# A change to a kernel

A Trainium2 kernel in raw Bass for eight cores. Each change is traced through the code before it is run; then its result is given, and at the end why.

## The inputs

From the reference program:

~~~python
kernel_name = 'mk_vit_tower_d2_tok_img256_r4_ace20c'
~~~

The reference program's inputs, by name, type and shape, before any split over the cores:

~~~text
x: float32 [16, 64, 128, 64]
L0_tok_W: float32 [64, 1152]
L0_attn_w_qkv: float32 [64, 192]
L0_attn_b_qkv: float32 [192]
L0_attn_w_proj: float32 [64, 64]
L0_attn_b_proj: float32 [64]
L0_ffn_gate_w: float32 [64, 16]
L0_ffn_gate_b: float32 [16]
L0_ffn_w1: float32 [16, 64, 128]
L0_ffn_b1: float32 [16, 128]
L0_ffn_w2: float32 [16, 128, 64]
L0_ffn_b2: float32 [16, 64]
L0_ffn_gamma: float32 [64]
L0_ffn_beta: float32 [64]
L1_attn_w_qkv: float32 [192, 64]
L1_attn_w_proj: float32 [64, 64]
L1_attn_b_proj: float32 [64]
L1_ffn_W_fx: float32 [64, 512]
L1_ffn_b_fx: float32 [512]
L1_ffn_W_x: float32 [64, 512]
L1_ffn_b_x: float32 [512]
L1_ffn_W_slice: float32 [64, 64]
L1_ffn_b_slice: float32 [64]
L1_ffn_W_q: float32 [64, 64]
L1_ffn_W_k: float32 [64, 64]
L1_ffn_W_v: float32 [64, 64]
L1_ffn_W_out: float32 [512, 64]
L1_ffn_b_out: float32 [64]
L1_ffn_temperature: float32 [1, 8, 1, 1]
~~~

## The kernel

This version passes the check below. Parts that the changes do not touch are left out, as marked.

~~~python
from contextlib import ExitStack
import numpy as np
import concourse.bass as bass
from concourse import mybir
ALU = mybir.AluOpType
ACT = mybir.ActivationFunctionType
AX = mybir.AxisListType
F32 = mybir.dt.float32
BF16 = mybir.dt.bfloat16
BF = np.dtype("bfloat16")
EPS = 1e-5
CORES = 8
NB = 2
P = 128
C = 64
T = 1024
NT = T // P
EPS_ROW = 96
ROOT_C = 8.0
FOLD = 7
FOLDS = -(-C // FOLD)
class Misc:
    def __init__(self, bank):
        self.bank, self.free = bank, None
    def take(self, pe):
        if self.free is not None:
            pe.wait_ge(*self.free)
def wide(v):
    return v.unsqueeze(2).broadcast_to([P, v.shape[1], C])
def dve_centre(dve, x, xc, xsq, sums, squares, sem, at, stages=range(5)):
# ... lines 31 to 44 left out
def pool_rstd(pool, rstd, squares, mhalf, sem):
    pool.tensor_tensor(rstd, squares, mhalf, ALU.pow).then_inc(sem, 1)
class Norm:
    def __init__(self, nc, ctx):
        def sb(n, shape, dt=F32):
            return ctx.enter_context(nc.sbuf_tensor(f"norm_{n}", shape, dt))
        def sem(n):
            return ctx.enter_context(nc.semaphore(f"norm_{n}"))
# ... lines 53 to 65 left out
    def pool_consts(self, pool):
        pool.memset(self.mhalf[:], -0.5).then_inc(self.consts_set, 1)
        for i in range(2):
            pool.memset(self.xn[i][:, :, C:C + 1], 1.0).then_inc(self.consts_set, 1)
        pool.memset(self.x12[:], 0.0).then_inc(self.consts_set, 1)
        pool.wait_ge(self.consts_set, 4)
    def dve_ln(self, dve, n, half, stages, h):
        s = slice(4 * half, 4 * half + 4)
        dve_centre(dve, h, self.xc[:, s], self.xsq[:, s], self.stat[:, 0, s], self.stat[:, 1, s], self.ln_step[half],
                   5 * n, stages)
    def pool_ln(self, pool, n, half):
        s = slice(4 * half, 4 * half + 4)
        pool.wait_ge(self.ln_step[half], 5 * n + 5)
        pool_rstd(pool, self.stat[:, 2, s], self.stat[:, 1, s], self.mhalf[:], self.rstd_done)
    def dve_scale(self, dve, n, half, xn):
        s = slice(4 * half, 4 * half + 4)
        dve.wait_ge(self.rstd_done, 2 * n + half + 1)
        dve.scalar_tensor_tensor(out=xn, in0=self.xc[:, s], scalar=ROOT_C, in1=wide(self.stat[:, 2, s]), op0=ALU.mult,
                                 op1=ALU.mult).then_inc(self.xn_done, 1)
    def split_source(self, n, k):
        return self.xn[n % 2][:, :, 0:C] if k < 2 else self.xn[n % 2][:, :, 1:C + 1]
    def act_x1(self, act, n, k):
        xn = self.split_source(n, k)
        act.wait_ge(self.xn_done, 2 * n + 2)
        if k:
            act.wait_ge(self.t_ready, 2 * k)
        act.activation(self.x12[:, :, 0, :], xn, ACT.Copy).then_inc(self.x1_done, 1)
        act.activation(self.x13[:, :, 0, :], xn, ACT.Copy).then_inc(self.x1_done, 1)
    def pool_split(self, pool, n, k):
        xn = self.split_source(n, k)
        pool.wait_ge(self.x1_done, 2 * k + 2)
        pool.tensor_tensor(self.x12[:, :, 1, :], xn, self.x12[:, :, 0, :], ALU.subtract).then_inc(self.split_done, 1)
        pool.tensor_tensor(self.rest[:], xn, self.x12[:, :, 0, :], ALU.subtract).then_inc(self.split_done, 1)
        pool.wait_ge(self.split_done, 3 * k + 2)
        pool.tensor_tensor(self.x13[:, :, 1, :], self.rest[:], self.x12[:, :, 1, :], ALU.subtract)\
            .then_inc(self.split_done, 1)
    def pe_turn(self, pe, k, misc, identb, which):
        x = (self.x12, self.x13)[which]
        pe.wait_ge(self.split_done, 3 * k + 2 + which)
        misc.take(pe)
        out = misc.bank[:].bitcast(BF16).rearrange("p (t q) -> p t q", t=NT)
        for t in range(NT):
            r = pe.transpose(out[:, t], x[:, t].rearrange("p k c -> p (k c)"), identb)
        r.then_inc(self.t_ready, 1)
        misc.free = (self.t_kept, 2 * k + which + 1)
    def act_keep(self, act, n, k, misc, which):
        xt = (self.xt12, self.xt13)[which][n % 2]
        act.wait_ge(self.t_ready, 2 * k + which + 1)
        act.activation(xt[:], misc.bank[:].bitcast(BF16).rearrange("p (t q) -> p t q", t=NT), ACT.Copy)\
           .then_inc(self.t_kept, 1)
def split3(eng, src, parts, rest, sem, at):
    eng.tensor_copy(parts[0], src).then_inc(sem, 1)
    eng.wait_ge(sem, at + 1)
    eng.tensor_tensor(rest, src, parts[0], ALU.subtract).then_inc(sem, 1)
    eng.wait_ge(sem, at + 2)
    eng.tensor_copy(parts[1], rest).then_inc(sem, 1)
    eng.wait_ge(sem, at + 3)
    eng.tensor_tensor(rest, rest, parts[1], ALU.subtract).then_inc(sem, 1)
    eng.wait_ge(sem, at + 4)
    eng.tensor_copy(parts[2], rest).then_inc(sem, 1)
    eng.wait_ge(sem, at + 5)
class Phase:
    def __init__(self, sync, gpsimd, scalar, tensor, vector, **ends):
        self.sync, self.gpsimd, self.scalar, self.tensor, self.vector = sync, gpsimd, scalar, tensor, vector
        self.ends = ends
def embed_phase(nc, ctx, mem, banks, norm, H, io):
    xs, ab, w18, dft, mw, ii = mem["xs"], mem["ab"], mem["w18"], mem["dft"], mem["mw"], mem["ii"]
    fold = banks[:, 6, :].rearrange("p (o k) -> p o k", o=C)
    halves = banks[:, 0:2, :].rearrange("p h (n v) -> p h n v", n=8)
    idle = banks[:, 5, :]
    both = banks[:, 2:4, :].rearrange("p h (b a c) -> p h b a c", b=NB, a=4)
    def sem(n):
        return ctx.enter_context(nc.semaphore(f"tok_{n}"))
    s_const, folded, mw_done = sem("const"), sem("folded"), sem("mw_done")
    x_loaded = [[sem(f"x_loaded{i}_{nh}") for nh in range(2)] for i in range(NB)]
    ab_ready, ab_kept, both_ready, h_done = sem("ab_ready"), sem("ab_kept"), sem("both_ready"), sem("h_done")
    def sync(sp):
        def step(what, b, arg):
            if what == "load":
                if b == 0:
                    sp.dma_start(w18[:], io["w18"]).then_inc(s_const, 16)
                    sp.dma_start(dft[:], io["dft"]).then_inc(s_const, 16)
                    sp.dma_start(ii[:], io["ii"]).then_inc(s_const, 16)
                for nh, rows in enumerate((slice(0, 9), slice(9, 17))):
                    sp.dma_start(xs[b][:, rows], io["x"][b][:, rows]).then_inc(x_loaded[b][nh], 16)
        return step
    def tensor(pe):
        def keep_warm(n):
            zeros = norm.x12[:].rearrange("p t k c -> p (t k c)")
            for _ in range(n):
                pe.matmul(idle, zeros[:, 0:P], zeros[:, 0:512], start=True, stop=True)
        def step(what, b, arg):
            if what == "load" and b == 0:
                pe.wait_ge(norm.consts_set, 4)
                keep_warm(WARM_UP[0])
                pe.wait_ge(s_const, 48)
                for th in range(2):
                    for g in range(FOLDS):
                        o0, o1 = FOLD * g, min(FOLD * (g + 1), C)
                        r = pe.matmul(fold[64 * th:64 * th + 64, o0:o1].rearrange("p o k -> p (o k)"), w18[:, g, :],
                                      dft[:, th, 0:8 * (o1 - o0)], start=True, stop=True, skip_group_check=True)
                r.then_inc(folded, 1)
                keep_warm(WARM_UP[1])
                pe.wait_ge(mw_done, 1)
            elif what == "halves":
                nh = arg
                pe.wait_ge(x_loaded[b][nh], 16)
                if b:
                    pe.wait_ge(ab_kept, 2 * b + nh - 1)
                for j in range(4):
                    for k in range(2):
                        r = pe.matmul(halves[64 * k:64 * k + 64, nh].rearrange("p n v -> p (n v)"), mw[:, k, j, :],
                                      xs[b][:, 8 * nh + k:8 * nh + k + 8, j, :],
                                      start=(j == 0), stop=(j == 3), skip_group_check=True)
                r.then_inc(ab_ready, 1)
                if b == 0 and nh == 0:
                    keep_warm(WARM_UP[2])
            elif what == "join":
                pe.wait_ge(ab_kept, 2 * b + 2)
                for half in range(2):
                    if b:
                        pe.wait_ge(h_done, 2 * b - 1 + half)
                    for a in range(4):
                        t = 4 * half + a
                        r = pe.matmul(both[:, half, b, a, :], ab[:, 8 * t:8 * t + 8, :].rearrange("p v n -> p (v n)"),
                                      ii[:], start=True, stop=True)
                    r.then_inc(both_ready, 1)
        return step
    def scalar(act):
        def step(what, b, arg):
            if what == "halves":
                nh = arg
                act.wait_ge(ab_ready, 2 * b + nh + 1)
                if b:
                    act.wait_ge(both_ready, 2 * b)
                act.activation(ab[:, :, 8 * nh:8 * nh + 8].rearrange("p v n -> p n v"), halves[:, nh], ACT.Copy)\
                   .then_inc(ab_kept, 1)
        return step
    def vector(dve):
        def step(what, b, arg):
            if what == "load" and b == 0:
                dve.wait_ge(folded, 1)
                dve.tensor_copy(mw[:].rearrange("p k j o -> p o (k j)"), fold).then_inc(mw_done, 1)
            elif what == "join":
                for half in range(2):
                    s = slice(4 * half, 4 * half + 4)
                    dve.wait_ge(both_ready, 2 * b + half + 1)
                    dve.tensor_copy(H[:, b, s], both[:, half, b]).then_inc(h_done, 1)
        return step
    return Phase(sync=sync, gpsimd=lambda pool: lambda *a: None, scalar=scalar, tensor=tensor, vector=vector,
                 h_done=h_done,
                 banks_read=[(ab_kept, 2 * NB), (h_done, 2 * NB), (mw_done, 1)])
class AttentionPlan:
    GH = 4
    QT = 4
    def __init__(self, heads, hd, causal, early, parts, steps, free):
        self.heads, self.hd, self.causal = heads, hd, causal
        self.R = 6 * hd + 3
        self.PACK = 2 if self.R <= 64 else 1
        self.units = [(b, h0, qh) for b in range(NB) for qh in range(2) for h0 in range(0, heads, self.GH)]
        self.U = len(self.units) // NB
        self.at = [(k, kt) for k, (_, _, qh) in enumerate(self.units) for kt in range(4 * qh + 4 if causal else NT)]
        self.STEPS = len(self.at) // NB
        self.maxima = [[(qt, kh, j, 128 * (qt % 4 + 1) if causal and kh == qt // 4 else 512)
                        for kh in range(2) if not (causal and kh > qh)
                        for qt in range(4 * qh, 4 * qh + 4) for j in range(self.GH)]
                       for _, _, qh in self.units]
        self.before = [sum(len(m) for m in self.maxima[:k]) for k in range(len(self.units) + 1)]
        listed = [(k, m) for k in range(len(self.units)) for m in range(len(self.maxima[k]))]
        self.first = [listed[early * i // parts:early * (i + 1) // parts] for i in range(parts)]
        self.first_ends = {k: next(i for i in range(parts) if early * (i + 1) // parts >= end)
                           for k, end in enumerate(self.before[1:]) if end <= early}
        self.early = early
        self.bank = [free[n % len(free)] if n < early else 3 + (n - early) % 3 for n in range(len(listed))]
        self.bank_before = [max((i for i in range(n) if self.bank[i] == self.bank[n]), default=None)
                            for n in range(len(listed))]
        ends = [early + sum(steps[:g + 1]) for g in range(len(steps))]
        self.found = [listed[end - n:end] for n, end in zip(steps, ends)]
        self.found_by = {k: g for g, here in enumerate(self.found) for k, _ in here}
    def width(self, g):
        k, kt = self.at[g]
        qh = self.units[k][2]
        q0 = max(P * kt, 512 * qh) if self.causal else 512 * qh
        return q0, 512 * (qh + 1) - q0, self.causal and kt >= 4 * qh
    def last(self, g):
        return g + 1 == len(self.at) or self.at[g + 1][0] != self.at[g][0]
    def granules(self, g, part, of):
        here = self.found[g]
        return here[int(len(here) * part / of + 0.5):int(len(here) * (part + 1) / of + 0.5)]
    def ended(self, g):
        return [k for k, last in self.found_by.items() if last == g]
def attention_phase(nc, ctx, mem, banks, misc, norm, H, name, plan, item, io, h_ready, earlier, banks_free):
    heads, hd, causal = plan.heads, plan.hd, plan.causal
    GH, R, PACK, QT, U, STEPS = plan.GH, plan.R, plan.PACK, plan.QT, plan.U, plan.STEPS
    units, maxima, width = plan.units, plan.maxima, plan.width
    SCALE = float(hd) ** -0.5
    PROBS = mem["probs"].shape[1] // GH
    SCORES = 3
    scores_t = banks[:, 0:SCORES, :]
    out_t = banks[:, 6, :]
    short = misc.bank
    opening = [misc, Misc(banks[:, 4, :]) if item == 0 else misc]
    EXPAND = item == 0
    EX_BANKS = (5, 6, 4)
    def expanded_here(b, half):
        return EXPAND and b == 0 and half == 0
    def way(b, half):
        return misc if b else opening[half]
# ... lines 274 to 279 left out
    def sb(n, shape, dt=F32):
        return ctx.enter_context(nc.sbuf_tensor(f"{name}_{n}", shape, dt))
    def sem(n):
        return ctx.enter_context(nc.semaphore(f"{name}_{n}"))
# ... lines 284 to 293 left out
    SR = 6 * hd if PACK == 2 else R
    stack = nc.dram_tensor(f"{name}_stack", [NB, 2, 2, SR, heads, T // 2], BF16, kind="Internal").ap()
# ... lines 296 to 305 left out
    o_ready, den_done, y_done = sem("o_ready"), sem("den_done"), sem("y_done")
    yt_ready, yt_kept, proj_ready, h_done = sem("yt_ready"), sem("yt_kept"), sem("proj_ready"), sem("h_done")
    loads = [(wqk, "wqk"), (wv, "wv"), (wp, "wp"), (bqk, "bqk"), (bv, "bv"), (bp, "bp")]
    if item == 0:
        loads += [(ident, "ident"), (identb, "identb"), (mask, "mask")]
    NCONST = 16 * len(loads)
    def sync(sp):
        def fetch(b, half):
            wait_stored(sp, b, half)
            if b == 0 and half == (1 if EXPAND else 0):
                if PACK == 2:
                    sp.wait_ge(s_zero, 4)
                else:
                    sp.wait_ge(s_fill, 32 * NB)
            for a in range(PACK):
                q_rows = stack[b, half, 0].rearrange("r (t a) x -> a r t x", a=PACK)[a]
                k_rows = stack[b, half, 1].rearrange("r (t a) x -> a r t x", a=PACK)[a]
                sp.dma_start(qs[b][64 * a:64 * a + SR, half], q_rows).then_inc(stack_read[b][half], 16)
                sp.dma_start(ks[b][64 * a:64 * a + SR, half, 0:heads].rearrange("p (t a) x -> p t a x", a=PACK)[:, :, a],
                             k_rows).then_inc(stack_read[b][half], 16)
        def send_rows(k):
            b, h0, qh = units[k]
            sp.wait_ge(mrow_kept, k + 1)
            for a in range(PACK):
                r0, t0, n = 64 * a + 6 * hd, h0 // PACK, GH // PACK
                sp.dma_start(qs[b][r0:r0 + 3, qh, t0:t0 + n], mrows[3 * QT * n * a:3 * QT * n * (a + 1), :])\
                  .then_inc(mrow_loaded, 16)
        def step(what, b, arg):
            if what == "loads":
                for dst, key in loads:
                    sp.dma_start(dst[:], io[key]).then_inc(s_const, 16)
                if EXPAND:
                    sp.dma_start(pickq[:], io["pickq"]).then_inc(s_pick, 16)
                    sp.dma_start(ones3[:], io["ones3"]).then_inc(s_pick, 16)
                for side in range(0 if PACK == 2 else 2):
                    for i in range(NB):
                        sp.dma_start(stack[i, :, side, 6 * hd:R].rearrange("f r h x -> f (r h) x"),
                                     io["mfill"][side].rearrange("r h (f x) -> f (r h) x", f=2)).then_inc(s_fill, 16)
            elif what == "fill":
                sp.wait_ge(s_zero, 4)
                for i in range(NB):
                    for half in range(2):
                        if not expanded_here(i, half):
                            for a in range(PACK):
                                rows = ks[i][64 * a + SR:64 * a + R, half].rearrange("p (t a) x -> p a t x", a=PACK)
                                sp.dma_start(rows[:, a], io["mfill"][1][:, 0:heads // PACK, 0:T // 2])\
                                  .then_inc(s_fill, 16)
            elif what == "stack":
                for side in range(1 if POOL_STORES else 2):
                    store(sp, b, arg, side, stack_written[arg])
            elif what == "fetch":
                fetch(b, arg)
            elif what == "rows":
                send_rows(arg)
            elif what == "do":
                for k in plan.ended(b * STEPS + arg - 2):
                    send_rows(k)
            elif what == "end":
                sp.wait_ge(mrow_loaded, 16 * PACK * U * NB)
        return step
    POOL_STORES = item == 0
    def store(eng, b, half, side, written):
        src = parts[64 * side:64 * side + 64, :, 512 * half:512 * half + 512]
        rows = stack[b, half, side, 0:6 * hd].rearrange("(g d) h t -> (d h) g t", d=hd)
        eng.wait_ge(parted[half], 4 * b + 4)
        if side == 0:
            groups = (src[:, 0:1].broadcast_to([64, 3, 512]), src[:, 1:2].broadcast_to([64, 2, 512]), src[:, 2:3])
        else:
            groups = (src[:, 0:3], src[:, 0:2], src[:, 0:1])
        for at, group in zip((slice(0, 3), slice(3, 5), slice(5, 6)), groups):
            eng.dma_start(rows[:, at], group).then_inc(written, 16)
    def wait_stored(eng, b, half):
        if expanded_here(b, half):
            eng.wait_ge(ex_ready, heads)
            return
        if POOL_STORES:
            stored = b + 1 - (1 if expanded_here(0, half) else 0)
            eng.wait_ge(keys_written[half], 48 * stored)
            eng.wait_ge(stack_written[half], 48 * stored)
        else:
            eng.wait_ge(stack_written[half], 96 * (b + 1))
    def expand_plan(u):
        return [(side, t) for t in (2 * u, 2 * u + 1) for side in (1, 0)]
    def split_qk(eng, b, half):
        s, at = slice(512 * half, 512 * half + 512), 4 * b
        eng.wait_ge(qk_kept, 4 * b + 2 * half + 2)
        eng.tensor_tensor(parts[:, 1, s], qk32[:, s], parts[:, 0, s], ALU.subtract).then_inc(parted[half], 1)
        eng.tensor_tensor(rest[:, s], qk32[:, s], parts[:, 0, s], ALU.subtract).then_inc(parted[half], 1)
        eng.wait_ge(parted[half], at + 2)
        eng.tensor_tensor(parts[:, 2, s], rest[:, s], parts[:, 1, s], ALU.subtract).then_inc(parted[half], 2)
    def gpsimd(pool):
        def step(what, b, arg):
            if what == "ln" and 4 in arg[1]:
                norm.pool_ln(pool, item + b, arg[0])
            elif what == "stack" and POOL_STORES:
                store(pool, b, arg, 1, keys_written[arg])
            elif what == "parts" and arg[1] == "pool":
                split_qk(pool, b, arg[0])
            elif what == "consts":
                if PACK == 2:
                    for i in range(2):
                        pool.memset(qs[i][:].bitcast(F32), 0.0).then_inc(s_zero, 1)
                        pool.memset(ks[i][:].bitcast(F32), 0.0).then_inc(s_zero, 1)
        return step
    def scalar(act_e):
        def maxima_rows(k):
            act_e.wait_ge(mrow_ready, k + 1)
            if k:
                act_e.wait_ge(mrow_loaded, 16 * PACK * k)
            act_e.activation(mrows[:], short[:].bitcast(BF16)[0:GH * 3 * QT, 0:P], ACT.Copy).then_inc(mrow_kept, 1)
        def keep_out(g):
            k = plan.at[g][0]
            act_e.wait_ge(pv_done, g + 1)
            if k:
                act_e.wait_ge(o_ready, k)
            act_e.activation(ot[:], out_t, ACT.Copy).then_inc(ot_kept, 1)
        def exponentials(g, heads_here):
            w, slot = width(g)[1], g % PROBS
            if g >= PROBS:
                act_e.wait_ge(pv_done, g + 1 - PROBS)
            for j in heads_here:
                n = GH * g + j
                act_e.wait_ge(st_ready, n + 1)
                act_e.activation(probs[:, GH * slot + j, 0:w], scores_t[:, n % SCORES, 0:w], ACT.Exp,
                                 scale=SCALE).then_inc(exp_done, 1)
        def step(what, b, arg):
            if what == "xt":
                act_e.wait_ge(xt_ready, 2 * b + arg + 1)
                src = way(b, arg).bank[:, 0:2 * P].rearrange("p (a c) -> p a c", a=2)
                act_e.activation(xt[:, 2 * arg:2 * arg + 2], src, ACT.Copy).then_inc(xt_kept, 1)
            elif what == "qk":
                if b:
                    act_e.wait_ge(parted[arg], 4 * b)
                    wait_stored(act_e, b - 1, arg)
                if b == 0:
                    act_e.wait_ge(s_const, NCONST)
                act_e.wait_ge(qk_ready, 2 * b + arg + 1)
                src = way(b, arg).bank[:].rearrange("p (e a c) -> p a e c", e=2, a=2)
                half = slice(512 * arg, 512 * arg + 512)
                dst = qk32[:, half].rearrange("p (a e c) -> p a e c", a=2, e=2)
                top = parts[:, 0, half].rearrange("p (a e c) -> p a e c", a=2, e=2)
                act_e.activation(dst, src, ACT.Identity, bias=bqk[:, 0:1]).then_inc(qk_kept, 1)
                act_e.activation(top, src, ACT.Identity, bias=bqk[:, 0:1]).then_inc(qk_kept, 1)
            elif what == "expand":
                for i, (side, t) in enumerate(expand_plan(arg)):
                    if side:
                        act_e.wait_ge(s_pick, 32)
                        act_e.wait_ge(s_zero, 4)
                        act_e.wait_ge(ex_ready, 4 * arg + i + 1)
                        act_e.activation(ks[0][0:C, 0, 2 * t], banks[0:C, EX_BANKS[(4 * arg + i) % 3], :], ACT.Identity,
                                         bias=ones3[0:C, 0:1]).then_inc(ex_act, 1)
                    elif t % 2 == 0:
                        act_e.wait_ge(ex_ready, 4 * arg + i + 1)
                        act_e.activation(qs[0][:, 0, t], banks[:, EX_BANKS[(4 * arg + i) % 3], :], ACT.Copy)\
                             .then_inc(ex_act, 1)
            elif what == "rows":
                maxima_rows(arg)
            elif what == "do":
                exponentials(b * STEPS + arg, range(GH - 1))
            elif what == "and":
                g = b * STEPS + arg
                exponentials(g, range(GH - 1, GH))
                for k in plan.ended(g - 2):
                    maxima_rows(k)
                if g and plan.last(g - 1):
                    keep_out(g - 1)
            elif what == "finish":
                keep_out(NB * STEPS - 1)
            elif what == "yt":
                act_e.wait_ge(yt_ready, b + 1)
                act_e.activation(yt[:], short[:].rearrange("p (a c) -> p a c", a=4), ACT.Copy).then_inc(yt_kept, 1)
        return step
    def tensor(pe):
        K = P if PACK == 2 else R
# ... lines 480 to 506 left out
        def maxima_rows(k):
            pe.wait_ge(mpath, 5 * k + 5)
            misc.take(pe)
            pe.transpose(short[:].bitcast(BF16)[0:GH * 3 * QT, 0:P], mparts_all[:], identb[:]).then_inc(mrow_ready, 1)
            misc.free = (mrow_kept, k + 1)
# ... lines 512 to 539 left out
        def find(g, part):
            for granule in plan.granules(g, part, 4):
                maximum(*granule)
# ... lines 543 to 638 left out
    def vector(dve):
        def maximum(k, m):
            qt, kh, j, w = maxima[k][m]
            n = plan.before[k] + m
            dve.wait_ge(max_ready, n + 1)
            dve.tensor_reduce(mxp[:, k % 4, j, qt % QT, kh:kh + 1], banks[:, plan.bank[n], 0:w], AX.X, ALU.max)\
               .then_inc(max_done, 1)
# ... lines 646 to 664 left out
        def step(what, b, arg):
# ... lines 666 to 693 left out
            elif what == "expand":
                for i, (side, t) in enumerate(expand_plan(arg)):
# ... lines 696 to 701 left out
                    elif t % 2:
                        dve.wait_ge(ex_ready, 4 * arg + i + 1)
                        dve.tensor_copy(qs[0][:, 0, t], banks[:, EX_BANKS[(4 * arg + i) % 3], :]).then_inc(ex_dve, 1)
            elif what == "v_add":
                dve.wait_ge(v_ready, b + 1)
# ... lines 707 to 741 left out
            elif what == "proj":
                dve.wait_ge(proj_ready, b + 1)
                dve.wait_ge(bias_added, b + 1)
                dve.tensor_tensor(h, h, short[:].rearrange("p (t c) -> p t c", t=NT), ALU.add).then_inc(h_done, 1)
        return step
    return Phase(sync=sync, gpsimd=gpsimd, scalar=scalar, tensor=tensor, vector=vector, h_done=h_done,
                 exp_done=exp_done, exp_total=GH * STEPS * NB, ot_kept=ot_kept, ot_total=U * NB, max_done=max_done,
                 max_total=plan.before[-1], pv_done=pv_done, pv_total=STEPS * NB)
def moe_phase(nc, ctx, mem, banks, misc, norm, H, item, io, h_ready, banks_free):
    E = 16
    ENDS, PAIRS, NTOP = 32, 16, 22
# ... lines 753 to 763 left out
    def sem(n):
        return ctx.enter_context(nc.semaphore(f"moe_{n}"))
    def adds(p):
        return p - p // 8
# ... lines 768 to 773 left out
    mo_ready, y_done, h_done = sem("mo_ready"), sem("y_done"), sem("h_done")
# ... lines 775 to 777 left out
    NCONST = 16 * len(small)
    def sync(sp):
        def step(what, b, arg):
            if what == "loads":
                sp.wait_ge(*mem["free"])
                for dst, key in small:
                    sp.dma_start(dst[:], io[key]).then_inc(s_const, 16)
                sp.dma_start(w1f[:], io["w1"]).then_inc(s_w1, 16)
                sp.dma_start(w2[:], io["w2"]).then_inc(s_w2, 16)
                sp.dma_start(sel[:], io["sel"]).then_inc(s_w2, 16)
        return step
    def gpsimd(pool):
        def add_pair(b, p):
            if p % 8:
                half = p // 8
                pool.wait_ge(yw_done, b * PAIRS + p + 1)
                if adds(p) > 1 or b:
                    pool.wait_ge(pair_added, b * 14 + adds(p) - 1)
                pool.tensor_tensor(yt[:, half, :], yt[:, half, :], yw[:, p % 2, :], ALU.add).then_inc(pair_added, 1)
        def step(what, b, arg):
            if what == "weights":
                pool.wait_ge(s_w1, 16)
                e4 = slice(4 * arg, 4 * arg + 4)
                split3(pool, w1f[:, e4], [w1p[k][:, e4] for k in range(3)], w1r[:, e4], w1_split, 6 * arg)
                pool.tensor_copy(w1p[2][64:128, e4], w1p[0][64:128, e4]).then_inc(w1_split, 1)
                pool.wait_ge(w1_split, 6 * arg + 6)
            elif what == "ln" and 4 in arg[1]:
                norm.pool_ln(pool, item + b, arg[0])
            elif what == "yln":
                pool.wait_ge(y_step, 5 * (2 * b + arg) + 5)
                s = slice(4 * arg, 4 * arg + 4)
                pool_rstd(pool, ystat[:, 2, s], ystat[:, 1, s], norm.mhalf[:], yrstd_done)
            elif what == "x1":
                norm.pool_split(pool, item + b, b)
            elif what == "and" and arg % 2:
                if arg > 1:
                    add_pair(b, arg // 2 - 1)
                elif b:
                    add_pair(b - 1, PAIRS - 1)
            elif what == "finish":
                add_pair(NB - 1, PAIRS - 1)
        return step
    def scalar(a):
        def step(what, b, arg):
            if what == "x1":
                norm.act_x1(a, item + b, b)
            elif what in ("turn0", "turn1"):
                norm.act_keep(a, item + b, b, misc, int(what[-1]))
            elif what == "top2":
                a.wait_ge(top_step, NTOP * b + 13)
                a.activation(top[:, 5, :], top[:, 4, :], ACT.Exp).then_inc(exp_ready, 1)
            elif what == "gt":
                a.wait_ge(gt_ready, b + 1)
                a.activation(gt[b][:], short[:].bitcast(BF16)[:, 0:512].rearrange("p (t q) -> p t q", t=4),
                             ACT.Copy).then_inc(gt_kept, 1)
            elif what == "do":
                s, n = arg, b * ENDS + arg
                if n == 0:
                    a.wait_ge(s_const, NCONST)
                a.wait_ge(z_ready, n + 1)
                if n >= 4:
                    a.wait_ge(yb_ready, b * PAIRS + (s // 2 - 1))
                a.activation(hs[:, s % 4, :], zb[:, s % 2, :], ACT.Relu, bias=b1[:, s % E:s % E + 1])\
                 .then_inc(relu_done, 1)
            elif what == "and":
                s = arg
                if s % 2:
                    p, m = s // 2, b * PAIRS + s // 2
                    a.wait_ge(w_ready, m + 1)
                    if m >= 2:
                        a.wait_ge(yw_done, m - 1)
                    a.activation(ws[:, p % 2, :], wb, ACT.Copy).then_inc(w_kept, 1)
        return step
    def tensor(pe):
        def second(b, p):
            n = b * PAIRS + p
            pe.wait_ge(relu_done, b * ENDS + (2 * p + 2))
            if n >= 2:
                pe.wait_ge(yw_done, n - 1)
            for k in range(2):
                r = pe.matmul(yb[64 * k:64 * k + 64, p % 2, :], w2[:, 2 * p % E + k, :], hs[:, (2 * p + k) % 4, :],
                              start=True, stop=True, skip_group_check=True)
            r.then_inc(yb_ready, 1)
# ... lines 861 to 926 left out
    def vector(dve):
        def e16(v):
            return v.unsqueeze(2).broadcast_to([P, NT, E])
        def top_wait(b, k, r):
            r.then_inc(top_step, 1)
            dve.wait_ge(top_step, NTOP * b + (k + 1))
        def largest(b, at, src, k):
            revs = rev[:].unsqueeze(1).broadcast_to([P, NT, E])
            top_wait(b, at, dve.tensor_reduce(top[:, k, :], src[:], AX.X, ALU.max))
            top_wait(b, at + 1, dve.tensor_tensor(tmp[:], src[:], e16(top[:, k, :]), ALU.is_equal))
            top_wait(b, at + 2, dve.tensor_tensor(tmp[:], tmp[:], revs, ALU.mult))
            top_wait(b, at + 3, dve.tensor_reduce(top[:, 2 + k, :], tmp[:], AX.X, ALU.max))
            top_wait(b, at + 4, dve.tensor_tensor(hit[k][:], revs, e16(top[:, 2 + k, :]), ALU.is_equal))
        def weigh_pair(b, p):
            n, half = b * PAIRS + p, p // 8
            dve.wait_ge(yb_ready, n + 1)
            dve.wait_ge(w_kept, n + 1)
            if p % 8 == 0:
                if b:
                    dve.wait_ge(mo_ready, 2 * b - 1 + half)
                dve.tensor_tensor(yt[:, half, :], yb[:, p % 2, :], ws[:, p % 2, :], ALU.mult).then_inc(yw_done, 1)
            else:
                if b or adds(max(p - 2, 0)):
                    dve.wait_ge(pair_added, b * 14 + adds(max(p - 2, 0)))
                dve.tensor_tensor(yw[:, p % 2, :], yb[:, p % 2, :], ws[:, p % 2, :], ALU.mult).then_inc(yw_done, 1)
        def step(what, b, arg):
# ... lines 953 to 999 left out
            elif what in ("joined0", "joined1"):
                half = int(what[-1])
                dve.wait_ge(mo_ready, 2 * b + half + 1)
                if b:
                    dve.wait_ge(h_done, 2 * b - 1 + half)
                s = slice(4 * half, 4 * half + 4)
                dve.tensor_tensor(y[:, s], mo, norm.xn[b][:, s, 0:C], ALU.add).then_inc(y_done, 1)
# ... lines 1007 to 1010 left out
            elif what == "yscale":
# ... lines 1012 to 1021 left out
                dve.wait_ge(yn, 3 * n + 3)
                dve.tensor_tensor(H[:, b, s], H[:, b, s], y[:, s], ALU.add).then_inc(h_done, 1)
            elif what == "and" and arg % 2:
                if arg > 1:
# ... lines 1026 to 1034 left out
def slice_phase(nc, ctx, mem, banks, misc, norm, H, item, io, out, h_ready, mem_free, xn_free, maxima_done,
                attention_done, xt_free):
    G, NH = 64, 8
    HG = NH * G
    NPE, NDVE, NACT = 6, 9, 7
    LAG = 3
# ... lines 1041 to 1046 left out
    (mx, ls, es, rs, wn, wt, xw, rn, st, qt, wqk, vo, sa, sx, at, zz, ot, res) = (
        mem[n] for n in "mx ls es rs wn wt xw rn st qt wqk vo sa sx at zz ot res".split())
    ident, identb = mem["ident"], mem["identb"]
    def sem(n):
        return ctx.enter_context(nc.semaphore(f"sl_{n}"))
# ... lines 1052 to 1065 left out
    NCONST = 16 * len(loads)
    def flat(x):
        return x.rearrange("p h g -> p (h g)")
    def by_head(x):
        return x.rearrange("p (h g) -> p h g", h=NH)
    def by_pair(x):
        return x.rearrange("p (k a g) -> p k a g", a=2, g=G)
    def sync(sp):
        def step(what, b, arg):
            if what == "loads":
                sp.wait_ge(*mem_free)
                for dst, key in loads:
                    sp.dma_start(dst[:], io[key]).then_inc(s_const, 16)
            elif what == "add_h":
                for half in range(2):
                    sp.wait_ge(h_added, 2 * b + half + 1)
                    t4 = slice(4 * half, 4 * half + 4)
                    sp.dma_start(out[b].rearrange("(t p) c -> p t c", p=P)[:, t4], res[b][:, t4])\
                      .then_inc(out_written, 16)
            elif what == "finish":
                sp.wait_ge(out_written, 32 * NB)
        return step
    def gpsimd(pool):
        def weigh(n):
            pool.wait_ge(summed, 2 * n + 2)
            if n >= 4:
                pool.wait_ge(wt_ready, n - 3)
            pool.tensor_tensor(by_head(wn[:, n % 4, :]), by_head(es[:, n % 2, :]),
                               rs[:, n % 2, 1, :].unsqueeze(2).broadcast_to([P, NH, G]), ALU.mult).then_inc(wn_ready, 1)
        def step(what, b, arg):
            if what == "loads":
                pool.wait_ge(*mem_free)
                for k, rows in enumerate((xw[:], vo[:])):
                    pool.memset(rows, 0.0).then_inc(zeroed, 1)
                    pool.wait_ge(zeroed, k + 1)
                pool.memset(xw[EPS_ROW:EPS_ROW + 1], 1.0).then_inc(zeroed, 1)
                pool.wait_ge(zeroed, 3)
                for i in range(2):
                    pool.memset(vo[C * i:C * i + C, :, i, C:C + 1], 1.0).then_inc(zeroed, 1)
                    pool.wait_ge(zeroed, 4 + i)
            elif what == "fold_x":
                pool.wait_ge(s_const, NCONST)
                others = wxt[0:C].rearrange("p h (s c) -> p (h s) c", s=2)[:, :, 0:C - 1]
                pool.tensor_tensor(others, others, wx0[:].unsqueeze(2).broadcast_to([C, 2 * NH, C - 1]),
                                   ALU.subtract).then_inc(less_first, 1)
                pool.wait_ge(less_first, 1)
            elif what == "weights":
                pool.wait_ge(ready_step, 3)
                split3(pool, wxs[:], [w[:] for w in wsp], wxr[:], w_split, 0)
                pool.tensor_copy(wsp[2][64:128], wsp[0][64:128]).then_inc(w_split, 1)
                pool.wait_ge(w_split, 6)
            elif what == "bias":
                if b == 0:
                    pool.wait_ge(s_const, NCONST)
                    for done in attention_done:
                        pool.wait_ge(*done)
                pool.wait_ge(*h_ready(b))
                pool.tensor_tensor(res[b][:], H[:, b], bo[:].unsqueeze(1).broadcast_to([P, NT, C]), ALU.add)\
                    .then_inc(res_done, 1)
            elif what == "ln" and 4 in arg[1]:
                norm.pool_ln(pool, item + b, arg[0])
            elif what == "x1":
                norm.pool_split(pool, item + b, 2 + b)
            elif what == "do" and arg % 2:
                if b or arg > 1:
                    weigh(b * NT + arg // 2 - 1)
            elif what == "tail":
                weigh(NB * NT - 1)
        return step
    def scalar(a):
        def keep(b, t, bank=wtp):
            n = b * NT + t
            a.wait_ge(wt_ready, n + 1)
            a.activation(wt[b][:, :, P * t:P * t + P], bank.rearrange("p (k q) -> p k q", k=4), ACT.Copy)\
             .then_inc(wt_kept, 1)
        def step(what, b, arg):
            n = NACT * b
            if what == "x1":
                norm.act_x1(a, item + b, 2 + b)
            elif what in ("turn0", "turn1"):
                a.wait_ge(*xt_free)
                norm.act_keep(a, item + b, 2 + b, misc, int(what[-1]))
            elif what == "sums":
                a.wait_ge(zeroed, 5)
                a.wait_ge(xw_ready, b + 1)
                a.activation(xw[0:C + 1], xwp[0:C + 1, :], ACT.Copy).then_inc(xw_kept, 1)
            elif what == "qk":
                a.wait_ge(pe_result, NPE * b + 2)
                a.activation(flat(qt[:]), mb[:, 0:HG // 2], ACT.Copy).then_inc(act_result, 2)
            elif what == "v_out":
                a.wait_ge(pe_result, NPE * b + 3)
                for i in range(2):
                    s = slice(C * i, C * i + C)
                    a.activation(vo[s, :, i, 0:C], otp[s, 0:256].rearrange("p (k c) -> p k c", k=4), ACT.Copy)\
                     .then_inc(act_result, 1)
            elif what == "exps":
                a.wait_ge(dve_result, NDVE * b + 6)
                a.activation(sa[:], sa[:], ACT.Exp, scale=float(C) ** -0.5).then_inc(act_result, 1)
            elif what == "turn_p":
                a.wait_ge(pe_result, NPE * b + 5)
                a.activation(flat(at[:]), ma[:, 0:256], ACT.Copy).then_inc(act_result, 2)
            elif what == "spread_out":
                for half, side in enumerate(sides):
                    a.wait_ge(spread_ready, 2 * b + half + 1)
                    a.activation(ot[side], otp[side, :], ACT.Copy).then_inc(ot_kept, 1)
            elif what == "do":
                t = arg // 2
                n = b * NT + t
                if arg % 2 == 0:
                    if n >= 2:
                        a.wait_ge(wn_ready, n - 1)
                    a.wait_ge(centred, 2 * n + 2)
                    a.activation(es[:, t % 2, :], ls[:, t % 2, :], ACT.Exp).then_inc(es_ready, 1)
                elif t >= LAG:
                    keep(b, t - LAG)
                elif b:
                    keep(b - 1, NT - LAG + t)
            elif what == "turns":
                for t in range(NT - LAG, NT):
                    keep(b, t, last_turns[t - NT + LAG])
        return step
    def tensor(pe):
        def keep_warm(n):
            pe.wait_ge(wt_kept, NB * NT)
            for _ in range(n):
                pe.matmul(lg[:, 0, :], identb[:], wsp[0][:], start=True, stop=True)
# ... lines 1192 to 1331 left out
        def sums(n):
            dve.wait_ge(es_ready, n + 1)
            dve.tensor_reduce(rs[:, n % 2, 0, :], by_head(es[:, n % 2, :]), AX.X, ALU.add).then_inc(summed, 1)
            dve.wait_ge(summed, 2 * n + 1)
            dve.reciprocal(rs[:, n % 2, 1, :], rs[:, n % 2, 0, :]).then_inc(summed, 1)
# ... lines 1337 to 1408 left out
def tower_order():
    order = []
    def put(phase, b, *steps):
        for s in steps:
            what, arg = s if isinstance(s, tuple) else (s, None)
            order.append((phase, what, b, arg))
    def do(phase, b, first, end):
        for g in range(first, end):
            put(phase, b, ("do", g), *(() if phase == "slice" else (("and", g),)))
# ... lines 1418 to 1431 left out
    put("tok", 1, "join")
    put("attn0", 0, ("rows", 0))
    put("moe", 0, "loads")
    put("attn0", 0, ("expand", 1), "bias", ("max0", 16), ("max0", 17), ("max0", 18), ("max0", 19), ("max0", 20),
# ... lines 1436 to 1594 left out
    put("attn1", 1, ("qk", 0))
    put("attn1", 0, ("max0", 38), ("max0", 39), ("rows", 0))
    put("attn1", 1, ("parts", (0, "dve")))
    do("moe", 1, 31, 32)
# ... lines 1599 to 1646 left out
    do("slice", 0, 4, 6)
    do("attn1", 1, 15, 16)
    do("slice", 0, 6, 7)
    put("attn1", 1, ("sec", 0), "finish", ("sec", 1))
    do("slice", 0, 7, 8)
    put("attn1", 1, "yt")
    do("slice", 0, 8, 10)
    put("attn1", 1, "proj")
    put("slice", 1, ("ln", (0, (0,))), ("ln", (0, (1,))), ("ln", (1, (0,))), ("ln", (1, (1,))), ("ln", (0, (2,))),
        ("ln", (0, (3,))), ("ln", (0, (4,))), ("ln", (1, (2,))), ("ln", (1, (3,))), ("ln", (1, (4,))), "scale",
        "x1")
    do("slice", 0, 10, 13)
    put("slice", 0, "bias")
    put("slice", 1, "turn0")
    do("slice", 0, 13, 14)
    put("slice", 1, "turn1", "bias")
    do("slice", 0, 14, 16)
    do("slice", 1, 0, 5)
    put("slice", 0, "sums")
    do("slice", 1, 5, 7)
    put("slice", 0, "means")
    do("slice", 1, 7, 9)
    put("slice", 0, "qk", "v_out")
    do("slice", 1, 9, 11)
    put("slice", 0, "scores", "exps")
    do("slice", 1, 11, 13)
    put("slice", 0, "turn_p")
    do("slice", 1, 13, 16)
    put("slice", 0, "outputs", "spread_out")
    put("slice", 1, "tail")
    put("slice", 0, "add_h")
    put("slice", 1, "sums", "means", "turns", "qk", "v_out", "scores", "exps", "turn_p", "outputs", "spread_out",
        "add_h", "finish")
    put("attn0", 0, "end")
    put("attn1", 0, "end")
    return order
WARM_UP = (6, 6, 2)
FOUND0 = (12, 7, 16, 4, 0, 2, 3, 9, 6, 4, 5, 0, 0, 10, 4, 0, 4, 7, 6, 6, 2, 6, 3, 2, 6, 3, 4, 7, 2, 4, 3, 0, 5,
          5, 7, 0, 0, 0, 0, 0, 0, 0, 0, 0, 0, 0, 0, 0)
FOUND1 = (3, 0, 1, 2, 6, 3, 1, 5, 1, 3, 5, 9, 5, 4, 2, 6, 4, 6, 3, 4, 3, 0, 0, 0, 0, 0, 0, 0, 0, 0, 0, 0)
PLAN0 = AttentionPlan(8, 8, True, early=28, parts=28, steps=FOUND0, free=(4, 5, 6))
PLAN1 = AttentionPlan(4, 16, False, early=52, parts=52, steps=FOUND1, free=(4, 5))
def room(tensors, names=None):
    words = 0
    for name, kept in tensors.items():
        if names is None or name in names:
            for t in kept if isinstance(kept, list) else [kept]:
                words += int(np.prod(t.shape[1:])) * mybir.dt.size(t.dtype) // 4 + 8
    return words
def vit_tower_kernel(nc, io, out):
    with ExitStack() as ctx:
        def sb(n, shape, dt=F32, scope=ctx):
            return scope.enter_context(nc.sbuf_tensor(n, shape, dt))
        H = sb("h", [P, NB, NT, C])
        banks = ctx.enter_context(nc.psum_tensor("banks", [P, 8, 512], F32))
        misc = Misc(banks[:, 7, :])
        norm = Norm(nc, ctx)
        ident, identb = sb("ident", [P, P]), sb("identb", [P, P], BF16)
        with ExitStack() as scope:
            tok = dict(xs=[sb(f"tok_x{i}", [P, 17, 4, C], scope=scope) for i in range(2)],
                       ab=sb("tok_ab", [P, C, 16], scope=scope),
                       w18=sb("tok_w18", [18 * FOLD, FOLDS, C], scope=scope),
                       dft=sb("tok_dft", [18 * FOLD, 2, 8 * FOLD], scope=scope),
                       mw=sb("tok_mw", [P, 2, 4, C], scope=scope), ii=sb("tok_ii", [P, C], scope=scope))
        E = 16
        with ExitStack() as scope:
            def msb(n, shape, dt=F32):
                return sb("moe_" + n, shape, dt, scope)
            moe = dict(identb=identb)
            with ExitStack() as first:
                moe["w1f"], moe["w1r"] = sb("moe_w1f", [P, E, P], scope=first), sb("moe_w1r", [P, E, P], scope=first)
            for n, shape in (("hs", [P, 4, 512]), ("yw", [P, 2, 512]), ("yt", [P, 2, 512])):
                moe[n] = msb(n, shape)
# ... lines 1720 to 1731 left out
        G, NH = 64, 8
        HG = NH * G
# ... lines 1734 to 1765 left out
        def ends(phase, *pairs):
            return [(phase.ends[name], phase.ends[total]) for name, total in pairs]
        phases = {}
        p0 = phases["tok"] = embed_phase(nc, ctx, tok, banks, norm, H, io["tok"])
        p1 = phases["attn0"] = attention_phase(
            nc, ctx, attn, banks, misc, norm, H, "attn0", PLAN0, 0, io["attn0"],
            lambda b, half: (p0.ends["h_done"], 2 * b + half + 1), None, p0.ends["banks_read"])
        moe["free"] = (p0.ends["h_done"], 2 * NB)
        p2 = phases["moe"] = moe_phase(
            nc, ctx, moe, banks, misc, norm, H, 2, io["moe"], lambda b: (p1.ends["h_done"], b + 1),
            ends(p1, ("exp_done", "exp_total"), ("ot_kept", "ot_total")))
        p3 = phases["attn1"] = attention_phase(
            nc, ctx, attn, banks, misc, norm, H, "attn1", PLAN1, 4, io["attn1"],
            lambda b, half: (p2.ends["h_done"], 2 * b + half + 1), (p1.ends["h_done"], NB),
            ends(p2, ("relu_done", "relu_total"), ("yw_done", "yw_total"), ("w_kept", "yw_total")))
        phases["slice"] = slice_phase(
            nc, ctx, sl, banks, misc, norm, H, 6, io["slice"], out, lambda b: (p3.ends["h_done"], b + 1),
            (p2.ends["h_done"], 2 * NB), (p2.ends["y_done"], 2 * NB), (p3.ends["max_done"], p3.ends["max_total"]),
            ends(p3, ("pv_done", "pv_total"), ("exp_done", "exp_total"), ("ot_kept", "ot_total")), (p2.ends["z_ready"], p2.ends["relu_total"]))
        order = tower_order()
        block = ctx.enter_context(nc.Block())
        @block.sync
        def _(sp):
            steps = {name: phase.sync(sp) for name, phase in phases.items()}
            for name, what, b, arg in order:
                steps[name](what, b, arg)
        @block.gpsimd
        def _(pool):
            norm.pool_consts(pool)
            steps = {name: phase.gpsimd(pool) for name, phase in phases.items()}
            for name, what, b, arg in order:
                steps[name](what, b, arg)
        @block.scalar
        def _(act):
            steps = {name: phase.scalar(act) for name, phase in phases.items()}
            for name, what, b, arg in order:
                steps[name](what, b, arg)
        @block.tensor
        def _(pe):
            steps = {name: phase.tensor(pe) for name, phase in phases.items()}
            for name, what, b, arg in order:
                steps[name](what, b, arg)
        @block.vector
        def _(dve):
            steps = {name: phase.vector(dve) for name, phase in phases.items()}
            for name, what, b, arg in order:
                steps[name](what, b, arg)
def _rows(v, n=128):
    return np.broadcast_to(v, (n, v.shape[0]))
def _padded(w, rows=128):
    out = np.zeros((rows, w.shape[1]), np.float32)
    out[:w.shape[0]] = w
    return out
def _twice_on_diagonal(w):
    out = np.zeros((128, 128), np.float32)
    out[:64, :64] = w
    out[64:, 64:] = w
    return out
def _tok_arrays(x, W):
    B = x.shape[0]
# ... lines 1826 to 1838 left out
def _attn_arrays(w_qkv, b_qkv, w_proj, b_proj, heads, hd):
    C = 64
    def by_channel(w):
        return w.reshape(w.shape[0], heads, hd).transpose(0, 2, 1).reshape(w.shape[0], C)
# ... lines 1843 to 1854 left out
    if hd == 8:
        for side, groups in enumerate(((0, 0, 0, 1, 1, 2), (0, 1, 2, 0, 1, 0))):
            for g, k in enumerate(groups):
                for h in range(heads):
                    for d in range(hd):
# ... lines 1860 to 1893 left out
def kernel(**inputs):
# ... lines 1895 to 1897 left out
    def group(prefix, names):
        return [a[prefix + n] for n in names.split()]
# ... lines 1900 to 1905 left out
        slice=_slice_arrays(*group("L1_ffn_", "W_fx b_fx W_x b_x W_slice b_slice W_q W_k W_v W_out b_out "
                                   "temperature")))
    nc = bacc.Bacc("TRN2", target_bir_lowering=False, num_devices=CORES)
    shared, io = {}, {}
    for phase, named in phases.items():
        io[phase] = {}
        for n, v in named.items():
            shape = v.shape if (phase, n) != ("tok", "x") else (v.shape[0] // CORES,) + v.shape[1:]
            shared[f"{phase}_{n}_dram"] = np.ascontiguousarray(v)
            io[phase][n] = nc.dram_tensor(f"{phase}_{n}_dram", shape, mybir.dt.from_np(v.dtype),
                                          kind="ExternalInput").ap()
    out = nc.dram_tensor("out_dram", (2, 1024, 64), F32, kind="ExternalOutput").ap()
    vit_tower_kernel(nc, io, out)
    x = shared.pop("tok_x_dram")
    maps = [dict(shared, tok_x_dram=x[2 * c:2 * c + 2]) for c in range(CORES)]
# ... lines 1921 to 1923 left out
~~~

## The check

Each version is built for the chip and then run in the instruction-level simulator with its race detector on. The run must end, and the outputs must be finite and agree with the reference within bounds. A version can fail by a data race, a semaphore race, a deadlock, NaN or inf, wrong values, a read of memory that it has not written, or a refusal by the build. The simulator fills memory that was never written with NaN and refuses most reads of bytes that still belong to an earlier tile.

## Change 1, to the kernel above

~~~diff
--- before.py
+++ after.py
@@ -131,14 +131,18 @@
 def embed_phase(nc, ctx, mem, banks, norm, H, io):
     xs, ab, w18, dft, mw, ii = mem["xs"], mem["ab"], mem["w18"], mem["dft"], mem["mw"], mem["ii"]
     fold = banks[:, 6, :].rearrange("p (o k) -> p o k", o=C)
-    halves = banks[:, 0:2, :].rearrange("p h (n v) -> p h n v", n=8)
     idle = banks[:, 5, :]
     both = banks[:, 2:4, :].rearrange("p h (b a c) -> p h b a c", b=NB, a=4)
     def sem(n):
         return ctx.enter_context(nc.semaphore(f"tok_{n}"))
     s_const, folded, mw_done = sem("const"), sem("folded"), sem("mw_done")
-    x_loaded = [[sem(f"x_loaded{i}_{nh}") for nh in range(2)] for i in range(NB)]
+    x_loaded = [[sem(f"x_loaded{i}_{n}") for n in range(PIECES[i])] for i in range(NB)]
     ab_ready, ab_kept, both_ready, h_done = sem("ab_ready"), sem("ab_kept"), sem("both_ready"), sem("h_done")
+    def pieces(b, nh):
+        n = PIECES[b] // 2
+        return [(n * nh + i, 16 // PIECES[b]) for i in range(n)]
+    def through(b, nh):
+        return sum(PIECES[:b]) + PIECES[b] // 2 * (nh + 1)
     def sync(sp):
         def step(what, b, arg):
             if what == "load":
@@ -146,8 +150,10 @@
                     sp.dma_start(w18[:], io["w18"]).then_inc(s_const, 16)
                     sp.dma_start(dft[:], io["dft"]).then_inc(s_const, 16)
                     sp.dma_start(ii[:], io["ii"]).then_inc(s_const, 16)
-                for nh, rows in enumerate((slice(0, 9), slice(9, 17))):
-                    sp.dma_start(xs[b][:, rows], io["x"][b][:, rows]).then_inc(x_loaded[b][nh], 16)
+                for n in range(PIECES[b]):
+                    size = 16 // PIECES[b]
+                    rows = slice(size * n + 1 if n else 0, size * n + size + 1)
+                    sp.dma_start(xs[b][:, rows], io["x"][b][:, rows]).then_inc(x_loaded[b][n], 16)
         return step
     def tensor(pe):
         def keep_warm(n):
@@ -169,19 +175,20 @@
                 pe.wait_ge(mw_done, 1)
             elif what == "halves":
                 nh = arg
-                pe.wait_ge(x_loaded[b][nh], 16)
                 if b:
-                    pe.wait_ge(ab_kept, 2 * b + nh - 1)
-                for j in range(4):
-                    for k in range(2):
-                        r = pe.matmul(halves[64 * k:64 * k + 64, nh].rearrange("p n v -> p (n v)"), mw[:, k, j, :],
-                                      xs[b][:, 8 * nh + k:8 * nh + k + 8, j, :],
-                                      start=(j == 0), stop=(j == 3), skip_group_check=True)
-                r.then_inc(ab_ready, 1)
+                    pe.wait_ge(ab_kept, through(b - 1, nh))
+                for n, size in pieces(b, nh):
+                    pe.wait_ge(x_loaded[b][n], 16)
+                    for j in range(4):
+                        for k in range(2):
+                            r = pe.matmul(banks[64 * k:64 * k + 64, PIECE_BANKS[b][n], 0:64 * size],
+                                          mw[:, k, j, :], xs[b][:, size * n + k:size * n + k + size, j, :],
+                                          start=(j == 0), stop=(j == 3), skip_group_check=True)
+                    r.then_inc(ab_ready, 1)
                 if b == 0 and nh == 0:
                     keep_warm(WARM_UP[2])
             elif what == "join":
-                pe.wait_ge(ab_kept, 2 * b + 2)
+                pe.wait_ge(ab_kept, through(b, 1))
                 for half in range(2):
                     if b:
                         pe.wait_ge(h_done, 2 * b - 1 + half)
@@ -195,11 +202,13 @@
         def step(what, b, arg):
             if what == "halves":
                 nh = arg
-                act.wait_ge(ab_ready, 2 * b + nh + 1)
                 if b:
                     act.wait_ge(both_ready, 2 * b)
-                act.activation(ab[:, :, 8 * nh:8 * nh + 8].rearrange("p v n -> p n v"), halves[:, nh], ACT.Copy)\
-                   .then_inc(ab_kept, 1)
+                for n, size in pieces(b, nh):
+                    act.wait_ge(ab_ready, sum(PIECES[:b]) + n + 1)
+                    act.activation(ab[:, :, size * n:size * n + size].rearrange("p v n -> p n v"),
+                                   banks[:, PIECE_BANKS[b][n], 0:64 * size].rearrange("p (n v) -> p n v", n=size),
+                                   ACT.Copy).then_inc(ab_kept, 1)
         return step
     def vector(dve):
         def step(what, b, arg):
@@ -214,7 +223,7 @@
         return step
     return Phase(sync=sync, gpsimd=lambda pool: lambda *a: None, scalar=scalar, tensor=tensor, vector=vector,
                  h_done=h_done,
-                 banks_read=[(ab_kept, 2 * NB), (h_done, 2 * NB), (mw_done, 1)])
+                 banks_read=[(ab_kept, through(NB - 1, 1)), (h_done, 2 * NB), (mw_done, 1)])
 class AttentionPlan:
     GH = 4
     QT = 4
@@ -1680,6 +1689,8 @@
     put("attn0", 0, "end")
     put("attn1", 0, "end")
     return order
+PIECES = (4, 2)
+PIECE_BANKS = ((0, 1, 4, 6), (0, 1))
 WARM_UP = (6, 6, 2)
 FOUND0 = (12, 7, 16, 4, 0, 2, 3, 9, 6, 4, 5, 0, 0, 10, 4, 0, 4, 7, 6, 6, 2, 6, 3, 2, 6, 3, 4, 7, 2, 4, 3, 0, 5,
           5, 7, 0, 0, 0, 0, 0, 0, 0, 0, 0, 0, 0, 0, 0)
~~~

### Trace

1. Hunks in order.
- `embed_phase` head: the `halves` view of banks 0-1 is removed. `x_loaded` becomes `PIECES[i]` semaphores per image, and the helpers `pieces` and `through` are added.
- `sync`: `xs[b]` is loaded by `PIECES[b]` DMAs instead of two.
- `tensor`, "halves": the wait on `ab_kept` changes value and comes first. A loop over pieces writes `banks[.., PIECE_BANKS[b][n], 0:64*size]`, with one `ab_ready` increment per piece.
- `tensor`, "join": the wait becomes `through(b, 1)`.
- `scalar`, "halves": one activation and one `ab_kept` increment per piece.
- `banks_read`: `ab_kept` total becomes `through(NB - 1, 1)`.
- Constants `PIECES = (4, 2)` and `PIECE_BANKS = ((0, 1, 4, 6), (0, 1))`.

2. Helpers by hand. `pieces(0, 0)` has n = 2 and gives [(0,4),(1,4)]; `pieces(0, 1)` gives [(2,4),(3,4)]. For b = 1, n = 1: [(0,8)] and [(1,8)]. `through(0,0)` = 2, `through(0,1)` = 4, `through(1,0)` = 5, `through(1,1)` = 6. The constants are module globals defined before `kernel` is called, so the late definition is harmless. All of `embed_phase` is printed, and no line still uses the `halves` view; only the step string "halves" remains.

3. Do the loads cover the rows that are read? For b = 0 size is 4: n = 0 loads rows 0:5, n = 1 loads 5:9, n = 2 loads 9:13, n = 3 loads 13:17. The matmul reads `size * n + k:size * n + k + size`: piece 0 reads 0..4, piece 1 reads 4..8, piece 2 reads 8..12, piece 3 reads 12..16. Row 4 for piece 1 comes from load 0, and the PE passed `x_loaded[0][0]` one piece earlier. Row 8 comes from load 1 and row 12 from load 2, both waited before. For b = 1, size 8, the loads are 0:9 and 9:17, and piece 1 reads 8..16 after both waits. Every byte read is behind a full 16 on its own semaphore; the DMA page of the Trainium skill advises one semaphore per in-flight slot, and these loads follow that. The DMAs write disjoint rows, so there is no overlap between them.

4. Shapes. Moving operand `xs[b][:, 4 rows, j, :]` is [128, 4, 64], 256 columns; the output is [64, 256] fp32, 1 KiB of a 2 KiB bank. For b = 1 it is 512 columns, a full bank. The output starts at partition 0 or 64, both legal column positions. The activation views the same 64*size columns as [128, size, 64] with `(n v)`, and writes `ab[:, :, size*n:size*n+size]` permuted to [128, size, 64]. Four pieces of 4 fill 0..15 of the last axis of `ab` [P, 64, 16], as two pieces of 8 do. ScalarE reading PSUM and writing SBUF is legal.

5. Could the interleaved groups clear one another's bits? The order is j outer, k inner: `start` at j = 0 for k = 0 clears quadrants 0-1 of the bank, and for k = 1 quadrants 2-3. By the PSUM page of the Trainium skill, groups in different quadrants of a bank are independent. Each piece has a bank of its own, so piece 1's start does not touch piece 0. Columns 256-511 are never read for b = 0. The sums accumulate properly.

6. Semaphore counts. `ab_ready`: b = 0 gives 1, 2, 3, 4; b = 1 gives 5, 6. ScalarE waits `sum(PIECES[:b]) + n + 1`: 1..4, then 5, 6. Matmuls complete in program order, so the increment on the last matmul of a piece covers the whole piece. `ab_kept` reaches 4 and then 6, all from ScalarE in order. `banks_read` asks for 6, which is the total; the count is attained, not exceeded.

7. Bank reuse for b = 1. The PE waits `ab_kept >= through(0, 0)` = 2 before writing bank 0, whose last reader is activation 1, and >= 4 before bank 1, last read by activation 2. These waits are stronger than needed. Can the stronger waits deadlock? Value 2 is produced by ScalarE's step ("halves", 0, 0), and 4 by ("halves", 0, 1). The old values 1 and 2 came from those same two steps, so the order between steps is unchanged. ScalarE has no wait on the PE in b = 0 beyond `ab_ready`. ScalarE's wait `both_ready >= 2` for b = 1 still comes from join 0, which needs `ab_kept` 4 from b = 0 alone. No cycle arises from the printed lines.

8. Bank 6 also holds `fold`. The PE writes it in "load", and VectorE reads it in the `mw` copy with `.then_inc(mw_done, 1)`. The PE waits `pe.wait_ge(mw_done, 1)` at the end of "load", ahead of every piece. Piece 3's write into bank 6 is therefore after VectorE's read has completed, with neither a race nor a bank collision.

9. Bank 4 and bank 6 toward attention. In attn0, `opening[1]` is `Misc(banks[:, 4, :])`, the expansion uses banks 5, 6, 4, and the early maxima use `free=(4, 5, 6)`. `Misc.free` starts as None, so the first `take` gives no wait for bank 4. Does anything order that first write after ScalarE's read of piece 2? The PE itself passes `ab_kept >= through(0, 1)` = 4 in join 0. Attention for half 1 of image 0 needs the normalised H, whose readiness is `h_done >= 2`, and that comes only after `both_ready` from join 0. Much of attn0's `tensor` is left out, but projection, expansion and maxima data all descend from `h_done`, hence from join 0. b = 1 never touches bank 4 or 6, so late tok work does not meet attention there.

10. Bank 5. `keep_warm(WARM_UP[2])` still follows both pieces of half 0 and writes `idle` in bank 5, which is not among `PIECE_BANKS`. While ScalarE reads banks 0, 1, 4 and 6 one after another, the PE writes other banks: piece 1 in bank 1 while bank 0 is read, then bank 5, 4, 6. Join 0 writes banks 2-3. No shared bank is in use by two engines.

11. WAR on `ab`. ScalarE for b = 1 waits `both_ready >= 2` before either piece, so both halves of join 0 have read `ab`. Join 1 waits for 6, the whole of `ab` rewritten. MoE memory reuse rests on `h_done >= 4`, which follows join 1, `ab_kept` 6, and all PE reads of `xs`.

12. Resources: two more semaphores than before, six in place of four for `x_loaded`. The Trainium skill's count is 256 per core; many declarations are in lines left out, so the total cannot be formed. No SBUF or PSUM is added.

13. Weighing. The riskiest new access is piece 2's write to bank 4, unguarded by `Misc.free`; `pe.wait_ge(ab_kept, through(b, 1))` in join 0 closes it, and `mw_done` closes bank 6. Counts, rows and shapes agree. What remains open is the semaphore total and unseen attention waits. The forecast is a pass.

Verdict before the run: it passes the check (chance of passing: 90 in 100).

### Result

The version passed the check. It also gave the right result on a Trainium2 chip.

## Why change 1 passed

A near version failed with a data race:

~~~text
PsumBankConflict: PSUM bank conflict (core 0): Activation READ(banks) and the earlier PE WRITE(banks) both use PSUM bank 0, partitions 0-31, and nothing orders them: the earlier instruction is PE instruction #47 and engine Activation is only synchronized with PE instructions through #40.
Prior Instruction I-1995 :  PE Matmult out=[dt.float32@banks_set+256:[[4096, 64], [1, 256]]] in=[dt.float32@tok_x0_set+1216:[[4352, 128], [256, 4], [1, 64]], dt.float32@tok_mw_set+192:[[512, 128], [1, 64]]] start_tensor_calc=False stop_tensor_calc=True tile_size=(128, 64) tile_position=(0, 0) 
[cut]
~~~

From that version to this one:

~~~diff
--- before.py
+++ after.py
@@ -132,5 +132,4 @@
     xs, ab, w18, dft, mw, ii = mem["xs"], mem["ab"], mem["w18"], mem["dft"], mem["mw"], mem["ii"]
     fold = banks[:, 6, :].rearrange("p (o k) -> p o k", o=C)
-    halves = banks[:, 0:2, :].rearrange("p h (n v) -> p h n v", n=8)
     idle = banks[:, 5, :]
     both = banks[:, 2:4, :].rearrange("p h (b a c) -> p h b a c", b=NB, a=4)
@@ -181,8 +180,7 @@
                 for n, size in pieces(b, nh):
                     pe.wait_ge(x_loaded[b][n], 16)
-                    at = size * n - 8 * nh
                     for j in range(4):
                         for k in range(2):
-                            r = pe.matmul(halves[64 * k:64 * k + 64, nh, at:at + size].rearrange("p n v -> p (n v)"),
+                            r = pe.matmul(banks[64 * k:64 * k + 64, PIECE_BANKS[b][n], 0:64 * size],
                                           mw[:, k, j, :], xs[b][:, size * n + k:size * n + k + size, j, :],
                                           start=(j == 0), stop=(j == 3), skip_group_check=True)
@@ -209,7 +207,7 @@
                 for n, size in pieces(b, nh):
                     act.wait_ge(ab_ready, sum(PIECES[:b]) + n + 1)
-                    at = size * n - 8 * nh
                     act.activation(ab[:, :, size * n:size * n + size].rearrange("p v n -> p n v"),
-                                   halves[:, nh, at:at + size], ACT.Copy).then_inc(ab_kept, 1)
+                                   banks[:, PIECE_BANKS[b][n], 0:64 * size].rearrange("p (n v) -> p n v", n=size),
+                                   ACT.Copy).then_inc(ab_kept, 1)
         return step
     def vector(dve):
@@ -1693,4 +1691,5 @@
     return order
 PIECES = (4, 2)
+PIECE_BANKS = ((0, 1, 4, 6), (0, 1))
 WARM_UP = (6, 6, 2)
 FOUND0 = (12, 7, 16, 4, 0, 2, 3, 9, 6, 4, 5, 0, 0, 10, 4, 0, 4, 7, 6, 6, 2, 6, 3, 2, 6, 3, 4, 7, 2, 4, 3, 0, 5,
~~~

Splitting image 0 into four pieces lets the PE fill one piece while ScalarE still evacuates the one before. The easiest break is giving both pieces of a half one bank.

The near version did that: `halves[64 * k:64 * k + 64, nh, at:at + size]` put pieces 0 and 1 in bank 0, at columns 0 and 256. Its message shows PE instruction #47 writing `banks_set+256` with 256 columns. The input offset 1216 is 4·256 + 192, so row 4, j = 3: piece 1, k = 0. Activation was synchronized only through #40, the end of piece 0's eight matmuls. The reading activation is piece 0's: ScalarE waits for `sum(PIECES[:b]) + n + 1`, which is 1 there, while piece 1's activation waits for 2, a count raised only by the matmul after #47.

The columns are disjoint, but the PSUM page's rule is per bank and quadrant: a different address there still collides. The message applies the same rule.

`PIECE_BANKS = ((0, 1, 4, 6), (0, 1))` gives each piece of image 0 its own bank. Warm-up uses bank 5. Bank 6's `fold` read is finished at `pe.wait_ge(mw_done, 1)`. Image 1 rewrites banks 0 and 1 only after `ab_kept` reaches 2 and 4.

The passing parent had one piece per half in its own bank. This version also gave the right result on the chip.

The trace in hindsight. The forecast was right. Step 10 decided it: piece 1 goes "in bank 1 while bank 0 is read", the separation the near version lacked.

Step 5 is too wide as worded: "Columns 256-511 are never read for b = 0". The `mw` copy reads all of `fold`, 512 columns of bank 6, in the "load" step at b == 0; the statement holds only for the pieces' activations. The conclusion stands.

Step 13 ranked bank 4 as the riskiest write; the near run failed elsewhere, on adjacent pieces sharing a bank, which step 10 had ruled out for this version. Step 9 rested partly on attn0's left-out `tensor` lines, and step 12 on an uncounted semaphore total. The pass in the simulator shows both were acceptable to the build and detector for this version.

To carry over. When one PSUM evacuation is split so that the PE fills the next piece while another engine reads the last, check that the pieces lie in different banks (or quadrants), because disjoint columns of one bank still collide.
